# A change to a kernel

A Trainium2 kernel in raw Bass. Each change is traced through the code before it is run; then its result is given, and at the end why.

## The inputs

From the reference program:

~~~python
kernel_name = 'mk_sandwich_d1_jaxref_r4_f09347'
_drawn_inputs = setup_inputs
def setup_inputs(seed: int=0):
    np.random.seed(seed)
    _w = jnp.asarray
    def _L0_attn_setup():
        import jax, jax.numpy as jnp
        import numpy as np
        B, L, D, H = (4, 1024, 512, 16)
        HD = D // H
        EPS = 1e-09
        def phi(x):
            return jax.nn.elu(x) + 1.0
        key = jax.random.key(seed)
        k1, k2, k3 = jax.random.split(key, 3)
        x = jax.random.normal(k1, (B, L, D), dtype=jnp.float32)
        W_qkv = jax.random.normal(k2, (3 * D, D), dtype=jnp.float32) * D ** (-0.5)
        W_out = jax.random.normal(k3, (D, D), dtype=jnp.float32) * D ** (-0.5)
        return {'x': x, 'W_qkv': W_qkv, 'W_out': W_out}
    _L0_attn_in = _L0_attn_setup()
    def _L0_ffn_setup():
        import jax, jax.numpy as jnp
        import numpy as np
        GROUP_SIZE = 64
        def ternary_quant(w_fp32, g=GROUP_SIZE):
            w = w_fp32.astype(jnp.bfloat16)
            w_g = w.reshape(-1, g)
            scale = jnp.clip(jnp.mean(jnp.abs(w_g), axis=-1, keepdims=True), 1e-08, None)
            q = jnp.clip(jnp.round(w_g / scale), -1, 1)
            w_hat = (q * scale).reshape(w.shape)
            return w + jax.lax.stop_gradient(w_hat - w)
        def rms_norm(x):
            eps = jnp.finfo(x.dtype).eps.astype(jnp.float32)
            xf = x.astype(jnp.float32)
            inv = jax.lax.rsqrt(jnp.mean(xf * xf, axis=-1, keepdims=True) + eps)
            return (xf * inv).astype(x.dtype)
        key = jax.random.key(seed)
        k1, k2, k3 = jax.random.split(key, 3)
        B, S, D = (2, 512, 512)
        H = 4 * D
        x = jax.random.normal(k1, (B, S, D), dtype=jnp.float32).astype(jnp.bfloat16)
        w_gate_up = jax.random.normal(k2, (2 * H, D), dtype=jnp.float32) * 0.02
        w_proj = jax.random.normal(k3, (D, H), dtype=jnp.float32) * 0.02
        return {'x': x, 'w_gate_up': w_gate_up, 'w_proj': w_proj}
    _L0_ffn_in = _L0_ffn_setup()
    _d = {'L0_attn_x': _L0_attn_in['x'], 'L0_attn_W_qkv': _L0_attn_in['W_qkv'], 'L0_attn_W_out': _L0_attn_in['W_out'], 'L0_ffn_w_gate_up': _L0_ffn_in['w_gate_up'], 'L0_ffn_w_proj': _L0_ffn_in['w_proj']}
    _x0 = _d['L0_attn_x']
    _d['L0_attn_x'] = jax.random.normal(jax.random.fold_in(jax.random.key(seed), 1), (4, 1024, 512), dtype=_x0.dtype)
    del _x0
    return _d
def setup_inputs(seed=0):
    import zlib
    import numpy as np
    out = dict(_drawn_inputs(seed))
    spreads = {}
    factors = {}
    for name, (base, spread) in spreads.items():
        noise = np.random.default_rng([zlib.crc32(name.encode()), seed]).standard_normal(out[name].shape)
        drawn = base * np.exp(spread * noise) if base else spread * noise
        out[name] = jnp.asarray(drawn.astype(out[name].dtype))
    for name, factor in factors.items():
        out[name] = (out[name] * factor).astype(out[name].dtype)
    return out
~~~

## The kernel

This version passes the check below. Parts that the changes do not touch are left out, as marked.

~~~python
from contextlib import ExitStack
import concourse.bass as bass
from concourse import mybir
F32 = mybir.dt.float32
F32R = mybir.dt.float32r
BF16 = mybir.dt.bfloat16
FP16 = mybir.dt.float16
ALU = mybir.AluOpType
ACT = mybir.ActivationFunctionType
AX_X = mybir.AxisListType.X
P = 128
EPS_LN = 1e-5
EPS_ATT = 1e-9
EPS_RMS = 2.0 ** -23
ROUND = 1.5 * 2.0 ** 23
GROUP = 64
HEADS = 16
def sandwich_kernel(nc, x_in, w_qkv, w_out, w_gu, w_proj, out):
    B, L, D = x_in.shape
    FF = w_proj.shape[1]
    KD = D // P
    N = 512
    NT = N // P
    NC = B * L // N
    NG = 3 * KD
    MT = FF // P
    HR = KD
    assert L == 2 * N and KD == 4 and NT == 4 and MT == 16
    x_ch = x_in.rearrange("b l d -> (b l) d").rearrange("(c t p) d -> c p t d", t=NT, p=P)
    out_ch = out.rearrange("b l d -> (b l) d").rearrange("(c t p) d -> c p t d", t=NT, p=P)
    ctx = ExitStack()
    with ctx:
        base = (nc.sbuf_base + 31) // 32 * 32
        limit = nc.sbuf_usable_end
        place = {"at": base}
        def sb(name, shape, dt, offset=None):
            size = 1
            for n in shape[1:]:
                size *= n
            size *= 2 if dt in (BF16, FP16) else 4
            at = place["at"] if offset is None else offset
            if offset is None:
                place["at"] = at + (size + 31) // 32 * 32
                assert place["at"] <= limit, (name, place["at"], limit)
            return nc.alloc_sbuf_tensor_at(name, shape, dt, offset=at)
        def sem(name):
            return ctx.enter_context(nc.semaphore(name))
        wqkv_hi = sb("wqkv_hi", [P, KD, 3 * D], F32R)
        wqkv_lo = sb("wqkv_lo", [P, KD, 3 * D], F32R)
        wout_hi = sb("wout_hi", [P, KD, D], F32R)
        wout_lo = sb("wout_lo", [P, KD, D], F32R)
        wgu_t = sb("wgu_t", [P, KD, 2 * FF], BF16)
        wproj_t = sb("wproj_t", [P, MT, D], F32R)
        at_xn = place["at"]
# ... lines 55 to 63 left out
        at_sets = place["at"]
        tq = sb("tq", [P, 2, N], F32)
        tk = sb("tk", [P, 2, N], F32)
        tr = sb("tr", [P, 2, N], F32)
        ts = sb("ts", [P, 2, N], F32)
        at_ht = place["at"]
        ht = sb("ht", [P, 2, N], F32)
        acc = sb("acc", [P, N], F32)
        ident_f = sb("ident_f", [P, P], F32)
        ident_b = sb("ident_b", [P, P], BF16)
        columns = sb("columns", [P, 2 + NT], F32)
        ones, mhalf = columns[:, 0:1], columns[:, 1:2]
        ss_eps = columns[:, 2:]
        carry = sb("carry", [P, 2, KD], F32)
        LN = {}
        for which in ("1", "2", "3", "f"):
            vec = sb(f"vec{which}", [P, 4, NT], F32)
            LN[which] = dict(
                st=sb(f"st{which}", [P, NT, 6], F32), mv=sb(f"mv{which}", [P, NT, 2], F32),
                var=vec[:, 0], nm=vec[:, 1], rstd=vec[:, 2], nb=vec[:, 3],
                stats_s=sem(f"ln{which}_stats"), var_s=sem(f"ln{which}_var"),
                rstd_s=sem(f"ln{which}_rstd"), nb_s=sem(f"ln{which}_nb"))
        raw_a = [sb("raw_a0", [P, NT, D], F32, at_outt), sb("raw_a1", [P, NT, D], F32, at_outt + 4 * NT * D),
                 sb("raw_a2", [P, NT, D], F32, at_x3t), sb("raw_a3", [P, NT, D], F32, at_x1)]
        BATCHES = [("gu", 0), ("gu", 1)]
        for i in range(MT // 2):
            BATCHES += [("gu", m) for m in (2 * i + 2, ) if m < MT] + [("proj", i)] + [("gu", m) for m in (2 * i + 3, ) if m < MT]
        NBATCH = len(BATCHES)
        GU_AT = {m: BATCHES.index(("gu", m)) for m in range(MT)}
        PROJ_AT = {i: BATCHES.index(("proj", i)) for i in range(MT // 2)}
        BEFORE = 8
        QW = 2 * N
        QG = QW // GROUP
        RAW = 3
        raw_q = sb("raw_q", [P, RAW, N], F32)
        wr = sb("wr", [P, N], BF16)
        gsc = sb("gsc", [P, 3, QG], BF16)
        grs = sb("grs", [P, 3, QG], F32)
        def q_place(name, offset=None, offset_y=None):
            return (sb("wb_" + name, [P, QW], BF16, offset), sb("yq_" + name, [P, QW], BF16, offset_y))
        half = 2 * QW
        OWN = [q_place("own0"), q_place("own1")]
        ON_HT = q_place("ht", at_ht, at_ht + half)
        ON_X3T = [q_place(f"x3t{i}", at_x3t + 2 * i * half, at_x3t + (2 * i + 1) * half) for i in range(2)]
        ON_XN = [q_place(f"xn{i}", at_xn + 2 * i * half, at_xn + (2 * i + 1) * half) for i in range(2)]
        ON_SETS = [q_place(f"set{i}", at_sets + i * half, at_sets + (2 + i) * half) for i in range(2)]
        PLACES = OWN + 2 * ([ON_HT] + ON_X3T) + 2 * (OWN + ON_XN) + 2 * (OWN + ON_SETS)
        assert len(PLACES) == NBATCH
        LAST_ON_XN = max(b for b in range(NBATCH) if PLACES[b][0] is ON_XN[-1][0])
        def reader_before(b):
            before = [c for c in range(b) if PLACES[c][0] is PLACES[b][0]]
            return before[-1] if before else None
        ps = [ctx.enter_context(nc.psum_tensor(f"bank{b}", [P, N], F32)) for b in range(8)]
        setup_done = sem("setup_done")
        raw_a_in = [sem(f"raw_a_in{i}") for i in range(4)]
        raw_q_in = [sem(f"raw_q_in{i}") for i in range(RAW)]
        wa_t = sem("wa_t")
        wa_hi = sem("wa_hi")
        wa_lo = sem("wa_lo")
        q_wb = sem("q_wb")
        q_sum = sem("q_sum")
        q_scale = sem("q_scale")
        q_rec = sem("q_rec")
        q_y = sem("q_y")
        q_clip = sem("q_clip")
        q_tern = sem("q_tern")
        q_wh = sem("q_wh")
        q_diff = sem("q_diff")
        q_t = sem("q_t")
        q_round = sem("q_round")
        q_out = sem("q_out")
        passed_pool, passed_dve = sem("passed_pool"), sem("passed_dve")
        x_loaded = sem("x_loaded")
        xres_loaded = sem("xres_loaded")
# ... lines 138 to 173 left out
        def at(per_chunk, c, i):
            return per_chunk * c + (i + 1)
        def qkv_bank(start, g):
            return ps[4 + g % 4 if start or g < 4 or g >= 8 else g - 4]
        def gate_bank(start, m):
            return 0 if start else 2 * (m % 2)
        def wait_group_read(eng, c, g):
            j, part = divmod(g, 3)
            if part == 2:
                eng.wait_ge(kv_done, at(KD, c, j))
            else:
                eng.wait_ge(phi_act, at(2 * KD, c, 2 * j + part))
        def weight_tiles(first, last):
            return [(r, ps[r % 8]) for r in range(first, last)]
        def half_source(b, i):
            kind, n = BATCHES[b]
            if kind == "gu":
                return w_gu[i * FF + n * P:i * FF + (n + 1) * P, :]
            return w_proj.rearrange("(r p) k -> p r k", p=P)[:, :, (2 * n + i) * P:(2 * n + i + 1) * P]
        def half_place(b, i):
            kind, n = BATCHES[b]
            if kind == "gu":
                return wgu_t[:, :, i * FF + n * P:i * FF + (n + 1) * P]
            return wproj_t[:, 2 * n + i].rearrange("p (r e) -> p r e", e=P)
        def own_instruction(eng):
            eng.sem_inc(passed_pool if eng is nc.gpsimd else passed_dve, 1)
        class Step:
            def __init__(self, which):
                self.odd = which % 2 == 1
                self.att = which < NC
                self.next = which < NC - 1
        def run_steps(eng, step):
            with eng.Fori(1, NC // 2 - 1) as i:
                step(2 * i, Step(2))
                step(2 * i + 1, Step(3))
            for s in range(NC - 2, NC + 1):
                step(s, Step(s))
        block = ctx.enter_context(nc.Block())
        @block.sync
        def _(sp):
            def load_raw(i):
                rows = w_qkv[i * 4 * P:(i + 1) * 4 * P, :] if i < 3 else w_out
                sp.dma_start(raw_a[i][:], rows.rearrange("(t p) k -> p t k", p=P)).then_inc(raw_a_in[i], 16)
            def load_halves(first, last):
                for n in range(first, last):
                    if n >= RAW:
                        sp.wait_ge(q_wb, n - RAW + 1)
                    src = half_source(n // 2, n % 2)
                    dst = raw_q[:, n % RAW]
                    if len(src.shape) == 3:
                        dst = dst.rearrange("p (r e) -> p r e", e=P)
                    sp.dma_start(dst, src).then_inc(raw_q_in[n % RAW], 16)
# ... lines 226 to 238 left out
            sp.dma_start(xn[:], x_ch[2]).then_inc(x_loaded, 16)
            load_halves(2 * (LAST_ON_XN + 4), 2 * NBATCH)
            def finish(s, do):
                sp.wait_ge(y_ready, NT * s)
                if do.att:
                    sp.dma_start(x1[:], x_ch[s]).then_inc(xres_loaded, 16)
                sp.dma_start(out_ch[s - 1], xn[:]).then_inc(stored, 16)
            def step(s, do):
                if do.next:
                    sp.wait_ge(t3_done, KD * s)
                    sp.dma_start(xn[:], x_ch[s + 1]).then_inc(x_loaded, 16)
                finish(s, do)
# ... lines 251 to 254 left out
        def _(pe):
            def transpose_raw(first, last):
                for r, bank in weight_tiles(first, last):
                    if r % KD == 0:
                        pe.wait_ge(raw_a_in[r // KD], 16)
                    if r >= 8:
                        pe.wait_ge(wa_hi, r - 7)
                        pe.wait_ge(wa_lo, r - 7)
                    for k in range(KD):
                        done = pe.transpose(bank[:, k * P:(k + 1) * P],
                                            raw_a[r // KD][:, r % KD, k * P:(k + 1) * P], ident_f[:])
                    done.then_inc(wa_t, 1)
            def transpose_x(c):
                for k in range(KD):
                    for t in range(NT):
                        if k == 0:
                            pe.wait_ge(xn1_ready, at(NT, c, t))
                        last = pe.transpose(ps[k][:, t * P:(t + 1) * P], xn[:, t, k * P:(k + 1) * P], ident_f[:])
                    last.then_inc(t1_done, 1)
            def transpose_weights(b):
                wb, yq = PLACES[b]
                pe.wait_ge(q_diff, b + 1)
                for i in range(2):
                    if b >= 1:
                        pe.wait_ge(q_out, 2 * b - 1 + i)
                    for n in range(KD):
                        cols = slice((i * KD + n) * P, (i * KD + n + 1) * P)
                        for part, w in enumerate((wb, yq)):
                            last = pe.matmul(ps[2 + i][:, n * P:(n + 1) * P], w[:, cols], ident_b[:],
                                             start=(part == 0), stop=(part == 1))
                    last.then_inc(q_t, 1)
# ... lines 286 to 295 left out
            def transpose_x1(f, wait_bank):
                for k in range(KD):
                    wait_bank(k)
                    for t in range(NT):
                        if k == 0:
                            pe.wait_ge(xn3_ready, at(NT, f, t))
                        last = pe.transpose(ps[k][:, t * P:(t + 1) * P], xn[:, t, k * P:(k + 1) * P], ident_f[:])
                    last.then_inc(t3_done, 1)
            def gate_up(f, m, start=False):
                for which, first_row, done in ((0, m * P, gate_done), (1, FF + m * P, up_done)):
                    bank = ps[gate_bank(start, m) + which]
                    if m == 0 and which == 0:
                        pe.wait_ge(x3t_hi, KD * (f + 1))
                        pe.wait_ge(x3t_lo, KD * (f + 1))
                    before = m - 1 if start else m - 2
                    if before >= 0:
                        pe.wait_ge(h_done if which else silu_done, at(MT, f, before))
                    if start:
                        pe.wait_ge(q_out, 2 * (GU_AT[m] + 1))
                    for n in range(2 * KD):
                        part, k = divmod(n, KD)
                        last = pe.matmul(bank[:], wgu_t[:, k, first_row:first_row + P], x3t[:, part, k],
                                         start=(n == 0), stop=(n == 2 * KD - 1))
                    last.then_inc(done, 1)
            def project(f, k, start=False, att=True):
                pe.wait_ge(h_hi, at(MT, f, k))
                pe.wait_ge(h_lo, at(MT, f, k))
                if start:
                    pe.wait_ge(q_out, 2 * (PROJ_AT[k // 2] + 1))
                for t in range(NT):
                    if k == 0:
                        if att:
                            wait_group_read(pe, f + 1, 8 + t)
                        else:
                            pe.wait_ge(fin_x, at(NT, f - 1, t))
                    for part in range(2):
                        last = pe.matmul(ps[4 + t][:], hid[:, part, k % HR, t * P:(t + 1) * P], wproj_t[:, k],
                                         start=(k == 0 and part == 0), stop=(k == MT - 1 and part == 1))
                last.then_inc(pr_done, 1)
            def square_sums(s, do):
                if do.next:
                    pe.wait_ge(xt_hi, KD * (s + 2))
                    pe.wait_ge(xt_lo, KD * (s + 2))
                pe.wait_ge(acc_done, (MT - 1) * s)
                for t in range(NT):
                    last = pe.matmul(ps[3][:, t:t + 1], acc[:, t * P:(t + 1) * P], ones[:], start=True, stop=True)
                last.then_inc(ss_done, 1)
            def project_att(s, t):
                n = 0
                for part_o, w in ((0, wout_hi), (0, wout_lo), (1, wout_hi)):
                    for k in range(KD):
                        last = pe.matmul(ps[t][:], outt[:, part_o, k, t * P:(t + 1) * P], w[:, k],
                                         start=(n == 0), stop=(n == 3 * KD - 1))
                        n += 1
                last.then_inc(out_done, 1)
            def close(s, do):
                pe.wait_ge(h_done, MT * s)
                if do.next:
                    transpose_x(s + 1)
                project(s - 1, MT - 1, att=do.att)
                if not do.att:
                    square_sums(s, do)
                    return
                pe.wait_ge(att_hi, KD * (s + 1))
                pe.wait_ge(att_lo, KD * (s + 1))
                for t in range(NT):
                    if do.next:
                        pe.wait_ge(xt_hi, at(KD, s + 1, t))
                        pe.wait_ge(xt_lo, at(KD, s + 1, t))
                    if t == 1:
                        square_sums(s, do)
                    if t == 3:
                        pe.wait_ge(ss_read, s)
                    project_att(s, t)
            def step(s, do):
                f = s - 1
                if do.att:
                    for g in range(NG):
                        if g == 0:
                            pe.wait_ge(xt_hi, KD * (s + 1))
                            pe.wait_ge(xt_lo, KD * (s + 1))
                        if g < 4:
                            pe.wait_ge(fin_x, at(NT, s - 2, g))
                        elif g < 8:
                            pe.wait_ge(ln2_x, at(NT, s - 1, g - 4))
                        else:
                            wait_group_read(pe, s, g - 8)
                        group(s, g)
                        if g == NG - 3:
                            transpose_x1(f, lambda k: wait_group_read(pe, s, 4 + k))
                else:
                    transpose_x1(f, lambda k: pe.wait_ge(ln2_x, at(NT, f, k)))
                for m in range(MT):
                    gate_up(f, m)
                    if m >= 2:
                        project(f, m - 2, att=do.att)
                project(f, MT - 2)
                close(s, do)
            def start():
                transpose_raw(0, NG)
                pe.wait_ge(wa_hi, NG)
                pe.wait_ge(wa_lo, NG)
                transpose_x(0)
                transpose_raw(NG, 4 * KD)
                pe.wait_ge(xt_hi, KD)
                pe.wait_ge(xt_lo, KD)
                weights_after = {5: 0, 7: 1, 9: 2, 11: 3}
                for g in range(NG):
                    if g < 4:
                        pe.wait_ge(wa_hi, NG + g + 1)
                        pe.wait_ge(wa_lo, NG + g + 1)
                    else:
                        wait_group_read(pe, 0, g - 4)
                    group(0, g, start=True)
                    if g in weights_after:
                        transpose_weights(weights_after[g])
                pe.wait_ge(q_out, 8)
                transpose_x(1)
                pe.wait_ge(xt_hi, 2 * KD)
                pe.wait_ge(xt_lo, 2 * KD)
                weights_after = {1: 4, 7: 5, 8: 6, 9: 7}
                for g in range(NG):
                    if g < 4:
                        wait_group_read(pe, 0, 8 + g)
                    else:
                        wait_group_read(pe, 1, g - 4)
                    group(1, g, start=True)
                    if g == 5:
                        pe.wait_ge(att_hi, KD)
                        pe.wait_ge(att_lo, KD)
                        for t in range(NT):
                            if t == 2:
                                pe.wait_ge(q_out, 10)
                            project_att(0, t)
                    if g == 7:
                        pe.wait_ge(ln2_x, NT)
                    if g in weights_after:
                        transpose_weights(weights_after[g])
                    if g == NG - 2:
                        pe.wait_ge(q_out, 2 * BEFORE)
                        transpose_x1(0, lambda k: None)
                for m in range(MT):
                    gate_up(0, m, start=True)
                    if m >= 2:
                        project(0, m - 2, start=True)
                    transpose_weights(BEFORE + m)
                project(0, MT - 2, start=True)
                pe.wait_ge(q_out, 2 * NBATCH)
                close(1, Step(1))
            pe.wait_ge(setup_done, 6)
            start()
            run_steps(pe, step)
        @block.scalar
        def _(act):
            def split_weights(first, last):
                for r, bank in weight_tiles(first, last):
                    act.wait_ge(wa_t, r + 1)
                    w, rows = (wqkv_hi, slice(r * P, (r + 1) * P)) if r < NG else (wout_hi, slice((r - NG) * P, (r - NG + 1) * P))
                    act.activation(w[:, :, rows], bank[:].rearrange("p (k n) -> p k n", k=KD), ACT.Copy).then_inc(wa_hi, 1)
            def cast(b):
                wb = PLACES[b][0]
                if reader_before(b) is not None:
                    act.wait_ge(q_t, 2 * (reader_before(b) + 1))
                for i in range(2):
                    n = 2 * b + i
                    act.wait_ge(raw_q_in[n % RAW], 16 * (n // RAW + 1))
                    act.activation(wb[:, i * N:(i + 1) * N], raw_q[:, n % RAW], ACT.Copy).then_inc(q_wb, 1)
            def put(b):
                for i in range(2):
                    act.wait_ge(q_t, 2 * b + i + 1)
                    src = ps[2 + i][:].rearrange("p (k n) -> p k n", n=P)
                    if BATCHES[b][0] == "gu":
                        act.activation(half_place(b, i), src, ACT.Copy).then_inc(q_out, 1)
                    else:
                        rounded = wr[:].rearrange("p (k n) -> p k n", n=P)
                        act.wait_ge(q_out, 2 * b + i)
                        act.activation(rounded, src, ACT.Copy).then_inc(q_round, 1)
                        act.wait_ge(q_round, 2 * BATCHES[b][1] + i + 1)
                        act.activation(half_place(b, i), rounded, ACT.Copy).then_inc(q_out, 1)
            def split_x(c):
                for k in range(KD):
                    act.wait_ge(t1_done, at(KD, c, k))
                    act.activation(xnt[:, 0, k], ps[k][:], ACT.Copy).then_inc(xt_hi, 1)
            def features(s, j, start=False):
                for part, (te, trl) in enumerate(((tq, tr), (tk, ts))):
                    g = 3 * j + part
                    act.wait_ge(qkv_done, at(NG, s, g))
                    if part == 0 and not (start and s == 0 and j < 2):
                        act.wait_ge(att_lo, KD * s + j - 1)
                    act.activation(trl[:, j % 2], qkv_bank(start, g)[:], ACT.Relu).then_inc(relu_act, 1)
                    act.activation(te[:, j % 2], qkv_bank(start, g)[:], ACT.Exp).then_inc(phi_act, 1)
            def out_hi(s, j, start=False):
                act.wait_ge(att_out, at(KD, s, j))
                if j == 0 and not (start and s == 0):
                    act.wait_ge(out_done, NT * s)
                act.activation(outt[:, 0, j], tr[:, j % 2], ACT.Copy).then_inc(att_hi, 1)
            def x3_hi(f):
                for k in range(KD):
                    act.wait_ge(t3_done, at(KD, f, k))
                    act.activation(x3t[:, 0, k], ps[k][:], ACT.Copy).then_inc(x3t_hi, 1)
            def hidden(s, m, att=True, start=False):
                f = s - 1
                act.wait_ge(gate_done, at(MT, f, m))
                if m < 2:
                    act.wait_ge(acc_done, (MT - 1) * f)
                elif m == 2:
                    act.wait_ge(sq_done, at(MT, f, 0))
                else:
                    act.wait_ge(acc_done, (MT - 1) * f + m - 2)
                act.activation(ht[:, m % 2], ps[gate_bank(start, m)][:], ACT.Silu).then_inc(silu_done, 1)
                act.wait_ge(h_done, at(MT, f, m))
                if m == 0:
                    if att:
                        act.wait_ge(qkv_done, NG * (s + 1))
                    act.wait_ge(pr_done, MT * f)
                if m >= HR:
                    act.wait_ge(pr_done, at(MT, f, m - HR))
                act.activation(hid[:, 0, m % HR], ht[:, m % 2], ACT.Copy).then_inc(h_hi, 1)
                act.wait_ge(h_lo, at(MT, f, m))
                if m == 0:
                    act.wait_ge(ss_done, f)
                    act.activation(acc[:], ht[:, 0], ACT.Square).then_inc(sq_done, 1)
                else:
                    act.activation(ht[:, m % 2], ht[:, m % 2], ACT.Square).then_inc(sq_done, 1)
            def close(s, do):
                if do.next:
                    act.wait_ge(pr_done, MT * s - 1)
                    for k in range(KD):
                        act.wait_ge(t1_done, at(KD, s + 1, k))
                        if k == KD - 1:
                            act.wait_ge(pr_done, MT * s)
                        act.activation(xnt[:, 0, k], ps[k][:], ACT.Copy).then_inc(xt_hi, 1)
            def step(s, do):
                if do.att:
                    features(s, 0), features(s, 1), out_hi(s, 0), features(s, 2)
                x3_hi(s - 1)
                if do.att:
                    out_hi(s, 1), features(s, 3)
                for m in range(MT):
                    hidden(s, m, do.att)
                    if m in (1, 3) and do.att:
                        out_hi(s, 2 + m // 2)
                close(s, do)
            def start():
                split_weights(0, NG)
                split_x(0)
                split_weights(NG, 4 * KD)
                cast(0), cast(1), cast(2), features(0, 0, True), cast(3), features(0, 1, True), cast(4), put(0)
                out_hi(0, 0, True), features(0, 2, True), put(1), out_hi(0, 1, True), features(0, 3, True), put(2), cast(5)
                put(3), cast(6)
                act.wait_ge(qkv_done, NG)
                split_x(1)
                out_hi(0, 2, True), features(1, 0, True), put(4), cast(7), out_hi(0, 3, True), features(1, 1, True)
                out_hi(1, 0, True), features(1, 2, True), put(5), cast(8), cast(9), put(6), out_hi(1, 1, True), put(7)
                x3_hi(0), features(1, 3, True), cast(10), cast(11)
                for m in range(MT):
                    hidden(1, m, start=True)
                    if m in (3, 5):
                        out_hi(1, 2 + m // 4, True)
                    put(BEFORE + m)
                    if BEFORE + 4 + m < NBATCH:
                        cast(BEFORE + 4 + m)
                close(1, Step(1))
            start()
            run_steps(act, step)
        @block.gpsimd
        def _(pool):
            for n, (t, v) in enumerate(((ident_f, 0.0), (ident_b, 0.0), (ones, 1.0), (mhalf, -0.5))):
                pool.memset(t[:], v).then_inc(setup_done, 1)
            pool.wait_ge(setup_done, 4)
            for t in (ident_f, ident_b):
                pool.affine_select(out=t[:], in_=t[:], compare_op=ALU.not_equal, fill=1.0, base=0,
                                   pattern=[[-1, P]], channel_multiplier=1).then_inc(setup_done, 1)
            def grouped(a):
                return a[:].rearrange("p (g e) -> p g e", e=GROUP)
            def spread(a):
                return a.unsqueeze(2).to_broadcast([P, QG, GROUP])
            def divide(b):
                wb, yq = PLACES[b]
                pool.wait_ge(q_rec, b + 1)
                pool.tensor_tensor(grouped(yq), grouped(wb), spread(grs[:, b % 3]), ALU.mult).then_inc(q_y, 1)
            def scale_back(b):
                yq = PLACES[b][1]
                pool.wait_ge(q_tern, b + 1)
                pool.tensor_tensor(grouped(yq), grouped(yq), spread(gsc[:, b % 3]), ALU.mult).then_inc(q_wh, 1)
            def rstd(which, c):
                q = LN[which]
                pool.wait_ge(q["var_s"], 2 * (c + 1))
# ... lines 584 to 588 left out
            def norm_x(c):
                rstd("1", c)
                for t in range(NT):
                    pool.tensor_scalar(xn[:, t], xn[:, t], LN["1"]["rstd"][:, t:t + 1], LN["1"]["nb"][:, t:t + 1],
                                       ALU.mult, ALU.add).then_inc(xn1_ready, 1)
            def numden(s, j):
                d = j % 2
                pool.wait_ge(phiq, at(KD, s, j))
                pool.wait_ge(kc_done, at(KD, s, j))
                pool.tensor_tensor(tk[:, d], tq[:, d], ts[:, d], ALU.mult).then_inc(den_mul, 1)
                pool.wait_ge(den_mul, at(KD, s, j))
                own_instruction(pool)
                pool.tensor_scalar(tk[:, d], tk[:, d], 1.0, EPS_ATT, ALU.mult, ALU.add).then_inc(den_ready, 1)
                pool.wait_ge(kvc_done, at(KD, s, j))
                pool.tensor_tensor(tq[:, d], tq[:, d], tr[:, d], ALU.mult).then_inc(num_ready, 1)
            def finish_x1(f):
                rstd("2", f)
                for t in range(NT):
                    pool.wait_ge(ln2_x, at(NT, f, t))
                    own_instruction(pool)
                    pool.tensor_scalar(x1[:, t], x1[:, t], 1.0, LN["2"]["nb"][:, t:t + 1], ALU.mult, ALU.add).then_inc(x1_ready, 1)
            def norm_x1(s, att=True, start=False):
                f = s - 1
                rstd("3", f)
                if att:
                    pool.wait_ge(t1_done, KD * (s + 1))
                if not start:
                    pool.wait_ge(stored, 16 * f)
                own_instruction(pool)
                for t in range(NT):
                    pool.tensor_scalar(xn[:, t], x1[:, t], LN["3"]["rstd"][:, t:t + 1], LN["3"]["nb"][:, t:t + 1],
                                       ALU.mult, ALU.add).then_inc(xn3_ready, 1)
            def add_square(f, m):
                if m >= 1:
                    pool.wait_ge(sq_done, at(MT, f, m))
                    if m > 1:
                        pool.wait_ge(acc_done, (MT - 1) * f + m - 1)
                    pool.tensor_tensor(acc[:], acc[:], ht[:, m % 2], ALU.add).then_inc(acc_done, 1)
            def close(s, do):
                f = s - 1
                rstd("f", f)
                pool.wait_ge(t3_done, KD * s)
                if do.next:
                    pool.wait_ge(t1_done, KD * (s + 2))
                for t in range(NT):
                    pool.wait_ge(fin_x, at(NT, f, t))
                    own_instruction(pool)
                    pool.tensor_scalar(xn[:, t], x1[:, t], 1.0, LN["f"]["nb"][:, t:t + 1], ALU.mult, ALU.add).then_inc(y_ready, 1)
            def step(s, do):
                finish_x1(s - 1)
                if do.att:
                    numden(s, 0)
                norm_x1(s, do.att)
                if do.att:
                    numden(s, 1), numden(s, 2), numden(s, 3)
                for m in range(MT):
                    add_square(s - 1, m)
                    if m == 9 and do.next:
                        norm_x(s + 1)
                close(s, do)
            def start():
                norm_x(0)
                divide(0), divide(1), scale_back(0), divide(2), scale_back(1), numden(0, 0)
                divide(3), scale_back(2), numden(0, 1), divide(4), scale_back(3), norm_x(1)
                numden(0, 2), scale_back(4), divide(5), numden(0, 3)
                numden(1, 0), divide(6), scale_back(5), finish_x1(0)
                numden(1, 1), scale_back(6), divide(7), norm_x1(1, start=True)
                scale_back(7), divide(8), numden(1, 2), scale_back(8), divide(9), scale_back(9), divide(10)
                for m in range(MT):
                    add_square(0, m)
                    if BEFORE + 2 + m < NBATCH:
                        scale_back(BEFORE + 2 + m)
                    if BEFORE + 3 + m < NBATCH:
                        divide(BEFORE + 3 + m)
                    if m == 1:
                        numden(1, 3)
                    if m == 11:
                        norm_x(2)
                close(1, Step(1))
            start()
            run_steps(pool, step)
        @block.vector
        def _(dve):
            def split_weights(first, last):
                for r, bank in weight_tiles(first, last):
                    dve.wait_ge(wa_hi, r + 1)
                    hi, lo, n = (wqkv_hi, wqkv_lo, r) if r < NG else (wout_hi, wout_lo, r - NG)
                    rows = slice(n * P, (n + 1) * P)
                    dve.tensor_tensor(lo[:, :, rows], bank[:].rearrange("p (k n) -> p k n", k=KD),
                                      hi[:].bitcast(F32)[:, :, rows], ALU.subtract).then_inc(wa_lo, 1)
            def scale(b):
                wb = PLACES[b][0]
                sums, scales = grs[:, b % 3], gsc[:, b % 3]
                dve.wait_ge(q_wb, 2 * (b + 1))
                dve.tensor_reduce(sums, wb[:].rearrange("p (g e) -> p g e", e=GROUP), AX_X, ALU.add,
                                  apply_absolute_value=True).then_inc(q_sum, 1)
                dve.wait_ge(q_sum, b + 1)
                dve.tensor_scalar(scales, sums, 1.0 / GROUP, 1e-8, ALU.mult, ALU.max).then_inc(q_scale, 1)
                dve.wait_ge(q_scale, b + 1)
                dve.reciprocal(sums, scales).then_inc(q_rec, 1)
            def ternary(b):
                y = PLACES[b][1][:]
                dve.wait_ge(q_y, b + 1)
                dve.tensor_scalar(y, y, 1.0, -1.0, ALU.min, ALU.max).then_inc(q_clip, 1)
                dve.wait_ge(q_clip, b + 1)
                dve.tensor_scalar(y, y, ROUND, ROUND, ALU.add, ALU.subtract).then_inc(q_tern, 1)
            def diff(b):
                wb, yq = PLACES[b]
                dve.wait_ge(q_wh, b + 1)
                dve.tensor_tensor(yq[:], yq[:], wb[:], ALU.subtract).then_inc(q_diff, 1)
# ... lines 699 to 714 left out
            def stats_x(c):
                stats("1", c, lambda t: xn[:, t], lambda t: dve.wait_ge(x_loaded, 16 * (c + 1)) if t == 0 else None)
            def front(s, j, odd, start=False):
                d = j % 2
                dve.wait_ge(phi_act, at(2 * KD, s, 2 * j))
                dve.scalar_tensor_tensor(tq[:, d], tq[:, d], 1.0, tr[:, d], ALU.min, ALU.add).then_inc(phiq, 1)
                dve.wait_ge(phi_act, at(2 * KD, s, 2 * j + 1))
                dve.scalar_tensor_tensor(tk[:, d], tk[:, d], 1.0, ts[:, d], ALU.min, ALU.add).then_inc(phik, 1)
                dve.wait_ge(qkv_done, at(NG, s, 3 * j + 2))
                dve.wait_ge(phiq, at(KD, s, j))
                dve.wait_ge(phik, at(KD, s, j))
                dve.tensor_tensor(tr[:, d], tk[:, d], qkv_bank(start, 3 * j + 2)[:], ALU.mult).then_inc(kv_done, 1)
                if odd:
                    dve.wait_ge(carry_done, 2 * KD * s)
                one = ones[:, 0:1].to_broadcast([P, N])
                dve.tensor_tensor_scan(ts[:, d], one, tk[:, d], carry[:, 1, j:j + 1] if odd else 0.0,
                                       ALU.mult, ALU.add).then_inc(kc_done, 1)
                dve.wait_ge(kv_done, at(KD, s, j))
                dve.tensor_tensor_scan(tr[:, d], one, tr[:, d], carry[:, 0, j:j + 1] if odd else 0.0,
                                       ALU.mult, ALU.add).then_inc(kvc_done, 1)
                dve.wait_ge(kc_done, at(KD, s, j))
                dve.tensor_copy(carry[:, 1, j:j + 1], ts[:, d, N - 1:N]).then_inc(carry_done, 1)
                dve.wait_ge(kvc_done, at(KD, s, j))
                dve.tensor_copy(carry[:, 0, j:j + 1], tr[:, d, N - 1:N]).then_inc(carry_done, 1)
            def back_reciprocal(s, j):
                d = j % 2
                dve.wait_ge(den_ready, at(KD, s, j))
                dve.reciprocal(tk[:, d], tk[:, d]).then_inc(rec_done, 1)
            def back_split(s, j):
                d = j % 2
                dve.wait_ge(num_ready, at(KD, s, j))
                dve.wait_ge(rec_done, at(KD, s, j))
                dve.wait_ge(carry_done, 2 * KD * s + 2 * (j + 1))
                dve.tensor_tensor(tr[:, d], tq[:, d], tk[:, d], ALU.mult).then_inc(att_out, 1)
                dve.wait_ge(att_hi, at(KD, s, j))
                dve.tensor_tensor(outt[:, 1, j], tr[:, d], outt[:].bitcast(F32)[:, 0, j], ALU.subtract).then_inc(att_lo, 1)
            def back(s, j):
                back_reciprocal(s, j)
                back_split(s, j)
            def stats_att(s):
                stats("2", s, lambda t: ps[t][:], lambda t: dve.wait_ge(out_done, at(NT, s, t)))
            def add_ln2(f):
                dve.wait_ge(xres_loaded, 16 * (f + 1))
                dve.wait_ge(LN["2"]["rstd_s"], f + 1)
                for t in range(NT):
                    dve.scalar_tensor_tensor(x1[:, t], ps[t][:], LN["2"]["rstd"][:, t:t + 1], x1[:, t],
                                             ALU.mult, ALU.add).then_inc(ln2_x, 1)
            def stats_x1(f):
                stats("3", f, lambda t: x1[:, t], lambda t: dve.wait_ge(x1_ready, at(NT, f, t)))
            def x3_lo(f):
                for k in range(KD):
                    dve.wait_ge(x3t_hi, at(KD, f, k))
                    dve.tensor_tensor(x3t[:, 1, k], ps[k][:], x3t[:, 0, k], ALU.subtract).then_inc(x3t_lo, 1)
            def hidden(f, m, start=False):
                dve.wait_ge(silu_done, at(MT, f, m))
                dve.wait_ge(up_done, at(MT, f, m))
                dve.tensor_tensor(ht[:, m % 2], ht[:, m % 2], ps[gate_bank(start, m) + 1][:], ALU.mult).then_inc(h_done, 1)
                dve.wait_ge(h_hi, at(MT, f, m))
                dve.tensor_tensor(hid[:, 1, m % HR], ht[:, m % 2], hid[:].bitcast(F32)[:, 0, m % HR],
                                  ALU.subtract).then_inc(h_lo, 1)
            def split_x(c):
                for k in range(KD):
                    dve.wait_ge(xt_hi, at(KD, c, k))
                    dve.tensor_tensor(xnt[:, 1, k], ps[k][:], xnt[:].bitcast(F32)[:, 0, k], ALU.subtract).then_inc(xt_lo, 1)
            def close(s, do):
                f = s - 1
                if do.next:
                    split_x(s + 1)
                dve.wait_ge(ss_done, s)
                dve.tensor_scalar(ss_eps[:], ps[3][:, 0:NT], EPS_LN / FF, EPS_LN * EPS_RMS, ALU.mult, ALU.add).then_inc(ss_read, 1)
                dve.wait_ge(ss_read, s)
                stats("f", f, lambda t: ps[4 + t][:], lambda t: dve.wait_ge(pr_done, MT * s) if t == 0 else None)
                dve.wait_ge(LN["f"]["rstd_s"], s)
                for t in range(NT):
                    dve.scalar_tensor_tensor(x1[:, t], ps[4 + t][:], LN["f"]["rstd"][:, t:t + 1], x1[:, t],
                                             ALU.mult, ALU.add).then_inc(fin_x, 1)
                if do.att:
                    stats_att(s)
            def step(s, do):
                f = s - 1
                add_ln2(f)
                if do.att:
                    front(s, 0, do.odd)
                stats_x1(f)
                if do.att:
                    back(s, 0), front(s, 1, do.odd), back_reciprocal(s, 1)
                x3_lo(f)
                if do.att:
                    back_split(s, 1), front(s, 2, do.odd), front(s, 3, do.odd)
                for m in range(MT):
                    hidden(f, m)
                    if do.att and m in (0, 2):
                        back_reciprocal(s, 2 + m // 2)
                    if do.att and m in (1, 3):
                        back_split(s, 2 + m // 2)
                    if m == 8 and do.next:
                        stats_x(s + 1)
                close(s, do)
            def start():
                split_weights(0, KD)
                stats_x(0)
                split_weights(KD, NG)
                split_x(0)
                split_weights(NG, 4 * KD)
                scale(0), scale(1), ternary(0), scale(2), ternary(1), diff(0), front(0, 0, False, True)
                ternary(2), scale(3), diff(1), back(0, 0), front(0, 1, False, True), ternary(3), scale(4), diff(2), back(0, 1)
                stats_x(1)
                front(0, 2, False, True), ternary(4), diff(3), back_reciprocal(0, 2), split_x(1), back_split(0, 2)
                front(0, 3, False, True), diff(4), scale(5), back(0, 3)
                front(1, 0, True, True), ternary(5), scale(6), stats_att(0), back_reciprocal(1, 0), add_ln2(0), back_split(1, 0)
                front(1, 1, True, True), ternary(6), diff(5), scale(7), stats_x1(0)
                front(1, 2, True, True), ternary(7), diff(6), scale(8), back(1, 1), diff(7), x3_lo(0)
                ternary(8), scale(9)
                for m in range(MT):
                    hidden(0, m, start=True)
                    if m == 0:
                        diff(8), ternary(9), scale(10)
                    if BEFORE + 2 + m < NBATCH:
                        ternary(BEFORE + 2 + m)
                    if BEFORE + 3 + m < NBATCH:
                        scale(BEFORE + 3 + m)
                    if BEFORE + 1 + m < NBATCH:
                        diff(BEFORE + 1 + m)
                    if m == 1:
                        front(1, 3, True, True)
                    if m in (2, 4):
                        back_reciprocal(1, 1 + m // 2)
                    if m in (3, 5):
                        back_split(1, 1 + m // 2)
                    if m == 10:
                        stats_x(2)
                close(1, Step(1))
            start()
            run_steps(dve, step)
_INS = ['L0_attn_x', 'L0_attn_W_qkv', 'L0_attn_W_out', 'L0_ffn_w_gate_up', 'L0_ffn_w_proj']
_OUTS = [((4, 1024, 512), 'float32')]
def kernel(**inputs):
    import numpy as _np
    import concourse.bacc as _bacc
    from concourse import mybir as _mybir
    from concourse.bass_utils import run_bass_kernel_spmd as _run
    nc = _bacc.Bacc("TRN2", target_bir_lowering=False, num_devices=1, dynamic_dma_scratch_size=1024)
    arrays, args = {}, []
    for name in _INS:
        a = _np.ascontiguousarray(inputs[name])
        arrays[f"in_{name}_dram"] = a
        args.append(nc.dram_tensor(f"in_{name}_dram", a.shape, _mybir.dt.from_np(a.dtype), kind="ExternalInput").ap())
    for i, (shape, dtype) in enumerate(_OUTS):
        dt = _mybir.dt.from_np(_np.dtype(dtype))
        args.append(nc.dram_tensor(f"out_{i}_dram", shape, dt, kind="ExternalOutput").ap())
    sandwich_kernel(nc, *args)
    r = _run(nc, [arrays], core_ids=[0])
    got = tuple(r.results[0][f"out_{i}_dram"] for i in range(len(_OUTS)))
    return got[0]
~~~

## The check

Each version is built for the chip and then run in the instruction-level simulator with its race detector on. The run must end, and the outputs must be finite and agree with the reference within bounds. A version can fail by a data race, a semaphore race, a deadlock, NaN or inf, wrong values, a read of memory that it has not written, or a refusal by the build. The simulator fills memory that was never written with NaN and refuses most reads of bytes that still belong to an earlier tile.

## Change 1, to the kernel above

~~~diff
--- before.py
+++ after.py
@@ -25,6 +25,7 @@
     NG = 3 * KD
     MT = FF // P
     HR = KD
+    LAG = 3
     assert L == 2 * N and KD == 4 and NT == 4 and MT == 16
     x_ch = x_in.rearrange("b l d -> (b l) d").rearrange("(c t p) d -> c p t d", t=NT, p=P)
     out_ch = out.rearrange("b l d -> (b l) d").rearrange("(c t p) d -> c p t d", t=NT, p=P)
@@ -87,11 +88,15 @@
                  sb("raw_a2", [P, NT, D], F32, at_x3t), sb("raw_a3", [P, NT, D], F32, at_x1)]
         BATCHES = [("gu", 0), ("gu", 1)]
         for i in range(MT // 2):
-            BATCHES += [("gu", m) for m in (2 * i + 2, ) if m < MT] + [("proj", i)] + [("gu", m) for m in (2 * i + 3, ) if m < MT]
+            BATCHES += [("gu", m) for m in (2 * i + 2, 2 * i + 3) if m < MT] + [("proj", i)]
         NBATCH = len(BATCHES)
         GU_AT = {m: BATCHES.index(("gu", m)) for m in range(MT)}
         PROJ_AT = {i: BATCHES.index(("proj", i)) for i in range(MT // 2)}
-        BEFORE = 8
+        BEFORE = 7
+        TWICE = (8,)
+        def beside(m, ahead):
+            first = BEFORE + m + sum(t < m for t in TWICE) + ahead
+            return range(first, min(NBATCH, first + 1 + (m in TWICE)))
         QW = 2 * N
         QG = QW // GROUP
         RAW = 3
@@ -107,8 +112,9 @@
         ON_X3T = [q_place(f"x3t{i}", at_x3t + 2 * i * half, at_x3t + (2 * i + 1) * half) for i in range(2)]
         ON_XN = [q_place(f"xn{i}", at_xn + 2 * i * half, at_xn + (2 * i + 1) * half) for i in range(2)]
         ON_SETS = [q_place(f"set{i}", at_sets + i * half, at_sets + (2 + i) * half) for i in range(2)]
-        PLACES = OWN + 2 * ([ON_HT] + ON_X3T) + 2 * (OWN + ON_XN) + 2 * (OWN + ON_SETS)
-        assert len(PLACES) == NBATCH
+        PLACES = OWN + [ON_HT] + ON_X3T + [ON_HT] + ON_X3T[:1] + 2 * (OWN + ON_XN) + 2 * (OWN + ON_SETS) + OWN
+        PLACES = PLACES[:NBATCH]
+        assert NBATCH == BEFORE + MT + len(TWICE)
         LAST_ON_XN = max(b for b in range(NBATCH) if PLACES[b][0] is ON_XN[-1][0])
         def reader_before(b):
             before = [c for c in range(b) if PLACES[c][0] is PLACES[b][0]]
@@ -387,9 +393,10 @@
                     transpose_x1(f, lambda k: pe.wait_ge(ln2_x, at(NT, f, k)))
                 for m in range(MT):
                     gate_up(f, m)
-                    if m >= 2:
-                        project(f, m - 2, att=do.att)
-                project(f, MT - 2)
+                    if m >= LAG:
+                        project(f, m - LAG, att=do.att)
+                for k in range(MT - LAG, MT - 1):
+                    project(f, k)
                 close(s, do)
             def start():
                 transpose_raw(0, NG)
@@ -413,7 +420,7 @@
                 transpose_x(1)
                 pe.wait_ge(xt_hi, 2 * KD)
                 pe.wait_ge(xt_lo, 2 * KD)
-                weights_after = {1: 4, 7: 5, 8: 6, 9: 7}
+                weights_after = {1: 4, 8: 5, 9: 6}
                 for g in range(NG):
                     if g < 4:
                         wait_group_read(pe, 0, 8 + g)
@@ -427,7 +434,7 @@
                             if t == 2:
                                 pe.wait_ge(q_out, 10)
                             project_att(0, t)
-                    if g == 7:
+                    if g == 8:
                         pe.wait_ge(ln2_x, NT)
                     if g in weights_after:
                         transpose_weights(weights_after[g])
@@ -436,10 +443,12 @@
                         transpose_x1(0, lambda k: None)
                 for m in range(MT):
                     gate_up(0, m, start=True)
-                    if m >= 2:
-                        project(0, m - 2, start=True)
-                    transpose_weights(BEFORE + m)
-                project(0, MT - 2, start=True)
+                    for b in beside(m, 0):
+                        transpose_weights(b)
+                    if m >= LAG:
+                        project(0, m - LAG, start=True)
+                for k in range(MT - LAG, MT - 1):
+                    project(0, k, start=True)
                 pe.wait_ge(q_out, 2 * NBATCH)
                 close(1, Step(1))
             pe.wait_ge(setup_done, 6)
@@ -546,15 +555,16 @@
                 act.wait_ge(qkv_done, NG)
                 split_x(1)
                 out_hi(0, 2, True), features(1, 0, True), put(4), cast(7), out_hi(0, 3, True), features(1, 1, True)
-                out_hi(1, 0, True), features(1, 2, True), put(5), cast(8), cast(9), put(6), out_hi(1, 1, True), put(7)
-                x3_hi(0), features(1, 3, True), cast(10), cast(11)
+                out_hi(1, 0, True), features(1, 2, True), put(5), cast(8), put(6), out_hi(1, 1, True)
+                x3_hi(0), features(1, 3, True), cast(9), cast(10)
                 for m in range(MT):
                     hidden(1, m, start=True)
                     if m in (3, 5):
                         out_hi(1, 2 + m // 4, True)
-                    put(BEFORE + m)
-                    if BEFORE + 4 + m < NBATCH:
-                        cast(BEFORE + 4 + m)
+                    for b in beside(m, 0):
+                        put(b)
+                    for b in beside(m, 4):
+                        cast(b)
                 close(1, Step(1))
             start()
             run_steps(act, step)
@@ -651,15 +661,15 @@
                 divide(0), divide(1), scale_back(0), divide(2), scale_back(1), numden(0, 0)
                 divide(3), scale_back(2), numden(0, 1), divide(4), scale_back(3), norm_x(1)
                 numden(0, 2), scale_back(4), divide(5), numden(0, 3)
-                numden(1, 0), divide(6), scale_back(5), finish_x1(0)
-                numden(1, 1), scale_back(6), divide(7), norm_x1(1, start=True)
-                scale_back(7), divide(8), numden(1, 2), scale_back(8), divide(9), scale_back(9), divide(10)
+                numden(1, 0), divide(6), scale_back(5), numden(1, 1), finish_x1(0)
+                scale_back(6), divide(7), norm_x1(1, start=True), numden(1, 2), scale_back(7), divide(8)
+                scale_back(8), divide(9)
                 for m in range(MT):
                     add_square(0, m)
-                    if BEFORE + 2 + m < NBATCH:
-                        scale_back(BEFORE + 2 + m)
-                    if BEFORE + 3 + m < NBATCH:
-                        divide(BEFORE + 3 + m)
+                    for b in beside(m, 2):
+                        scale_back(b)
+                    for b in beside(m, 3):
+                        divide(b)
                     if m == 1:
                         numden(1, 3)
                     if m == 11:
@@ -821,20 +831,19 @@
                 stats_x(1)
                 front(0, 2, False, True), ternary(4), diff(3), back_reciprocal(0, 2), split_x(1), back_split(0, 2)
                 front(0, 3, False, True), diff(4), scale(5), back(0, 3)
-                front(1, 0, True, True), ternary(5), scale(6), stats_att(0), back_reciprocal(1, 0), add_ln2(0), back_split(1, 0)
-                front(1, 1, True, True), ternary(6), diff(5), scale(7), stats_x1(0)
-                front(1, 2, True, True), ternary(7), diff(6), scale(8), back(1, 1), diff(7), x3_lo(0)
-                ternary(8), scale(9)
+                front(1, 0, True, True), ternary(5), scale(6), front(1, 1, True, True), stats_att(0)
+                ternary(6), add_ln2(0), diff(5), scale(7), stats_x1(0), back(1, 0), diff(6)
+                front(1, 2, True, True), back(1, 1), ternary(7), x3_lo(0), scale(8), diff(7)
                 for m in range(MT):
                     hidden(0, m, start=True)
                     if m == 0:
-                        diff(8), ternary(9), scale(10)
-                    if BEFORE + 2 + m < NBATCH:
-                        ternary(BEFORE + 2 + m)
-                    if BEFORE + 3 + m < NBATCH:
-                        scale(BEFORE + 3 + m)
-                    if BEFORE + 1 + m < NBATCH:
-                        diff(BEFORE + 1 + m)
+                        ternary(8), scale(9)
+                    for b in beside(m, 2):
+                        ternary(b)
+                    for b in beside(m, 3):
+                        scale(b)
+                    for b in beside(m, 1):
+                        diff(b)
                     if m == 1:
                         front(1, 3, True, True)
                     if m in (2, 4):
~~~

### Trace

1. The diff, in order.
- `LAG = 3`: a new constant.
- `BATCHES`: a proj batch now follows two gu batches.
- `BEFORE` goes 8 to 7, with `TWICE = (8,)` and the helper `beside(m, ahead)`.
- `PLACES`: new order, cut to `NBATCH`; `LAST_ON_XN` follows from it.
- PE `step`: projection lags three trips (`hid`, `h_hi`, `h_lo`, `pr_done`).
- PE `start`: transposes 5 and 6 at g = 8 and 9, the `ln2_x` wait at g = 8, and the loop uses `beside` on banks 2 and 3.
- ACT `start`: casts and puts renumbered.
- Pool `start`: `numden(1, 1)` before `finish_x1(0)`; `scale_back` and `divide` through `beside`.
- DVE `start`: reordered fronts and stats; `ternary`, `scale` and `diff` through `beside`.

2. Batches and places. The list is gu0 gu1 gu2 gu3 proj0 gu4 gu5 proj1 ... gu14 gu15 proj6 proj7, so NBATCH is 24. The assert gives 7 + 16 + 1 = 24. PLACES has 7 + 8 + 8 + 2 = 25 entries, cut to 24: 0,1 own; 2 ht; 3,4 x3t; 5 ht; 6 x3t0; 7,8 own; 9,10 xn; 11,12 own; 13,14 xn; 15,16 own; 17,18 sets; 19,20 own; 21,22 sets; 23 own0. `LAST_ON_XN` is 14. `PROJ_AT[i]` is 4 + 3i for i up to 6, and 23 for i = 7.

3. Do the shared places overlap live data? Batch 9 writes xn: `cast(9)` stands after `x3_hi(0)`, which waits `t3_done` for all four k, so PE has read xn. Batch 6 on x3t0: `put(6)` waits `q_t` 14 before ACT reaches `x3_hi(0)`. Batch 17 on tq and tk: `cast(17)` is `beside(6, 4)`, after `out_hi(1, 3)` at m = 5, whose `att_out` wait shows tq and tk of that set read. The overlaps hold.

4. `LAG` against the four `hid` slots. ACT at m = 4 waits `pr_done` for projection 0. PE issues that after `gate_up(3)`, which needs the silu and h results of earlier trips. At the tail, k = 13 and 14 follow the loop and 15 is in `close`. `hid[:, 0, 15 % 4]` needs projection 11, issued at m = 14. No cycle there.

5. Does the reordered prologue stall? DVE runs front(1,0), ternary(5), scale(6), front(1,1), stats_att(0), ternary(6), add_ln2(0). Pool runs numden(1,0), divide(6), scale_back(5), numden(1,1), finish_x1(0). numden(1,1) needs front(1,1), which precedes `add_ln2(0)` on DVE. front(1,1) needs group 5 of chunk 1 and features(1,1), and ACT reaches the latter without att_out of chunk 1. PE waits `ln2_x` only after group(1,8), whose own wait is `phi_act` 12. Next, diff(5) and diff(6) need scale_back(5) and (6); the latter follows finish_x1(0), which `add_ln2(0)` lets finish. put(6) needs transpose 6 at g = 9, and diff(6) stands before `back(1, 1)` on DVE. The prologue runs through. The body of `rstd` is left out; its placement relative to these waits is enough here.

6. Is a bank overwritten in the prologue? `transpose_weights(5)` writes banks 2 and 3 after `pe.wait_ge(ln2_x, NT)`, so DVE has finished with the attention projections. `transpose_x1(0)` waits `q_out` 14, which covers batches 0 to 6. Gate banks 0 and 1 are first written after `x3t_lo`. These orders hold.

7. The loop, first trips. Before it, Pool has issued divides 0 to 9 and scale_backs 0 to 8. DVE has issued ternaries 0 to 7, scales 0 to 8 and diffs 0 to 7, then ternary(8) and scale(9) at m = 0.
- m = 0 on DVE: `beside(0, 2)` is 9, `beside(0, 3)` is 10, `beside(0, 1)` is 8. ternary(9) needs divide(9), already issued by Pool and fed by scale(9).
- m = 0 on Pool: scale_back(9), then divide(10), fed by scale(10).
- m = 1: ternary(10), scale(11), diff(9); Pool scale_back(10), divide(11).

Each ternary(b) needs divide(b) from the Pool trip before, so single steps advance.

8. Trip m = 7. `first` is 7 + 7 + 0 + ahead. DVE: ternary(16), scale(17), diff(15). Pool: scale_back(16), divide(17). After it Pool has made 18 increments of `q_y` (batches 0 to 17), and DVE has made 18 of `q_rec` and 17 of `q_tern`.

9. Trip m = 8, the one in `TWICE`. `sum(t < m for t in TWICE)` is 0, since 8 < 8 is false, and the range has two members. `beside(8, 2)` is 17, 18; `beside(8, 3)` is 18, 19; `beside(8, 1)` is 16, 17. On DVE the loops run in full one after another: ternary(17), ternary(18), scale(18), scale(19), diff(16), diff(17). On Pool: scale_back(17), scale_back(18), divide(18), divide(19).

10. Can ternary(18) start? It holds `dve.wait_ge(q_y, b + 1)`, that is `q_y` >= 19. The only increment of `q_y` is in `divide`, and the 19th is divide(18). On Pool, scale_back(18) stands in front of it with `pool.wait_ge(q_tern, b + 1)`, `q_tern` >= 19, whose 19th increment is in ternary(18). DVE waits for Pool and Pool waits for DVE.

11. Is there another way to 19? divide(18) also waits `q_rec` >= 19, incremented by scale(18), which on DVE stands behind ternary(18). So DVE alone closes a second cycle: ternary(18) needs divide(18), which needs scale(18), queued after it. Engine waits block their queue in program order; VectorE and GpSimd queues are strict FIFO in the Trainium skill's PSUM page. No earlier trip issues batch 18: `beside(7, 3)` is only 17.

12. Remaining places. scale(19) would write `grs` and `gsc` slot 1 with diff(16) still behind it on DVE; the slot of batch 16 is read by scale_back(16). It is never reached. `beside(8, 0)` is 15, 16 on PE, needing diff(15) at DVE m = 7 and diff(16) at m = 8. PE passes transpose 15 and stops at transpose 16, since diff(16) lies behind ternary(18). ACT then stops at `put(16)`. The xn load's exact wait is in left-out lines; the final loads start at half 36, and batch 14 is transposed at m = 7, before the stall.

13. Weighing. Everything up to m = 7 closes by printed waits, and no earlier race was found. At m = 8 the mutual wait between ternary(18) and scale_back(18)/divide(18) depends on no timing, so it occurs on every schedule. The forecast is a deadlock in `start`, before any output of the later chunks is produced.

Verdict before the run: it deadlocks (chance of passing: 2 in 100).

### Result

The version deadlocked.

~~~text
DeadlockException: Deadlock detected!
simulate(): machine quiescent with 18 timeline(s) still parked — deadlock:
  core 0 I-1340: parked on SemWait { wait: SyncWait { sync_type: semaphore, id: 135, ant_name: Some("q_diff"), wait_mode: sem_ge_imm, wait_value: Some(17), wait_reg: None }, receive_overhead_ns: 12 }
  core 0 I-203: parked on SemWait { wait: SyncWait { sync_type: semaphore, id: 127, ant_name: Some("q_wb"), wait_mode: sem_ge_imm, wait_value: Some(39), wait_reg: None }, receive_overhead_ns: 0 }
  core 0 I-5722: parked on SemWait { wait: SyncWait { sync_type: semaphore, id: 136, ant_name: Some("q_t"), wait_mode: sem_ge_imm, wait_value: Some(33), wait_reg: None }, receive_overhead_ns: 4 }
  core 0 I-7170: parked on SemWait { wait: SyncWait { sync_type: semaphore, id: 133, ant_name: Some("q_tern"), wait_mode: sem_ge_imm, wait_value: Some(19), wait_reg: None }, receive_overhead_ns: 35 }
  core 0 I-8653: parked on SemWait { wait: SyncWait { sync_type: semaphore, id: 131, ant_name: Some("q_y"), wait_mode: sem_ge_imm, wait_value: Some(19), wait_reg: None }, receive_overhead_ns: 7 }
[cut]
~~~

## Trying a fix

Steps 9 to 11 found this fault. In the cut message `q_y` 19 is VectorE at `ternary(18)`, `q_tern` 19 is Pool at `scale_back(18)`, and `q_diff` 17 is PE at transpose 16. A repair must run the doubled trip batch by batch on Pool and VectorE.

~~~diff
--- before.py
+++ after.py
@@ -667,8 +667,9 @@
                 for m in range(MT):
                     add_square(0, m)
-                    for b in beside(m, 2):
-                        scale_back(b)
-                    for b in beside(m, 3):
-                        divide(b)
+                    for i in range(1 + (m in TWICE)):
+                        for b in beside(m, 2)[i:i + 1]:
+                            scale_back(b)
+                        for b in beside(m, 3)[i:i + 1]:
+                            divide(b)
                     if m == 1:
                         numden(1, 3)
@@ -839,10 +840,11 @@
                     if m == 0:
                         ternary(8), scale(9)
-                    for b in beside(m, 2):
-                        ternary(b)
-                    for b in beside(m, 3):
-                        scale(b)
-                    for b in beside(m, 1):
-                        diff(b)
+                    for i in range(1 + (m in TWICE)):
+                        for b in beside(m, 2)[i:i + 1]:
+                            ternary(b)
+                        for b in beside(m, 3)[i:i + 1]:
+                            scale(b)
+                        for b in beside(m, 1)[i:i + 1]:
+                            diff(b)
                     if m == 1:
                         front(1, 3, True, True)
~~~

`divide(18)` now precedes `scale_back(18)`, and `scale(18)` precedes `ternary(18)`. `diff(16)` precedes `scale(19)`, so `put(16)` can finish and `cast(19)` can follow. The slot of batch 16 is free, since `diff(16)`, which waits for `scale_back(16)`, precedes `scale(19)`. Other trips and the clipped ends keep their order. The risk is a race in trips 9 to 15 or in the lagged projection, which the deadlock hid; the printed waits cover both, so passing is likely. Chance of passing: 88 in 100.

The patched version passed the check.

The pass confirms that running each batch through its stages in turn on GpSimd and VectorE cures the deadlock; ACT and PE needed no edit. The doubled trip, `LAG` and the new `PLACES` all stay, so no part of the change is given up, and no further place needs mending. The two hunks were run only together, and the patched version was not run on a chip. The word "must" before the patch was too strong: by the printed waits, `scale(19)` could also stand between `diff(16)` and `ternary(18)`, which is not batch by batch. That order was not run.

## Why change 1 failed

A wait at the head of an engine's queue holds everything behind it, so any stage must stand ahead of every wait in its own queue that its result has to satisfy, directly or through other engines. This comes from the printed waits and from in-order queues, which the Trainium skill's PSUM page calls strict FIFO for these engines. Before the change each trip after `m = 0` handled one batch, so `divide(b)` came a trip before `ternary(b)`. A chip would hang too.

The trace in hindsight. The forecast was right, and by the real cause. Steps 9 and 10 decided it, and both hold.

Step 11 has two false phrases. "No earlier trip issues batch 18" is wrong as worded: `cast(18)` is issued at `m = 7`; the stages from `scale` on are what is missing. "DVE alone closes a second cycle" is also wrong: that cycle runs through `divide(18)` on GpSimd.

Step 12 treats `scale(19)` ahead of `diff(16)` as a question of slots. It is a further cycle: `scale(19)` needs `cast(19)`, which ACT issues after `put(16)`, and that needs transpose 16 and so `diff(16)`.

Step 5 leaned on the left-out `rstd`, and step 12 left the xn load's wait open; the patched version's pass shows that neither stalls the run. Step 13's "Everything up to m = 7 closes by printed waits" is therefore too broad, since part of that path lies in left-out lines.

To carry over. When a software-pipelined loop across engines sometimes takes two items in a trip, write out each engine's order for that trip and check that no wait stands ahead, in its own queue, of a stage that it needs, whether directly or through the queues of other engines.
